# A change to a kernel

A Trainium2 kernel in raw Bass for eight cores. Each change is traced through the code before it is run; then its result is given, and at the end why.

## The inputs

From the reference program:

~~~python
kernel_name = 'mk_hybrid_d1_jaxref_r8_1bf10c'
~~~

The reference program's inputs, by name, type and shape, before any split over the cores:

~~~text
L0_attn_a_x: float32 [4, 1024, 128]
L0_attn_a_W_kv: float32 [128, 32]
L0_attn_a_g_kv: float32 [32]
L0_attn_a_W_kdec: float32 [32, 128]
L0_attn_a_W_vdec: float32 [32, 128]
L0_attn_a_W_q: float32 [128, 64]
L0_attn_a_W_qdec: float32 [64, 128]
L0_attn_a_W_krope: float32 [128, 512]
L0_attn_a_W_qrope: float32 [64, 512]
L0_attn_a_W_o: float32 [128, 128]
L0_attn_b_time_decay: float32 [128]
L0_attn_b_time_first: float32 [128]
L0_attn_b_time_mix: float32 [128]
L0_attn_b_Wk: float32 [128, 128]
L0_attn_b_Wv: float32 [128, 128]
L0_attn_b_Wr: float32 [128, 128]
L0_attn_b_Wo: float32 [128, 128]
L0_ffn_W1: float32 [512, 128]
L0_ffn_b1: float32 [512]
L0_ffn_W2: float32 [128, 512]
L0_ffn_b2: float32 [128]
~~~

## The kernel

This version passes the check below. Parts that the changes do not touch are left out, as marked.

~~~python
import numpy as np
from concourse import mybir
from contextlib import ExitStack
F32 = mybir.dt.float32
F32R = mybir.dt.float32r
BF16 = mybir.dt.bfloat16
ALU = mybir.AluOpType
ACT = mybir.ActivationFunctionType
AX = mybir.AxisListType
NCORES, NBATCH = 8, 4
PER_BATCH = NCORES // NBATCH
P = 128
T, C = 1024, 128
NB = T // P
H = T // 2
HB = H // P
Q = 256
QB = Q // P
NCHUNK = T // Q
NHEAD, HD, ROPE = 16, 8, 32
QR, KVR = 64, 32
G, HG = 4, 4
GW = HG * HD
SCALE = float(1.0 / np.sqrt(np.float32(HD + ROPE)))
RMS_EPS, LN_EPS = 1e-6, 1e-5
NEVER = -3.0e38
HIDDEN = -1.0e30
# ... lines 28 to 33 stand in the diff
VROW = NHEAD * VS + VW - VS + 1
# ... lines 35 to 41 stand in the diff
GROUPS = list(range(G - 1, -1, -1))
STAGES = [(c, g) for c in range(NCHUNK) for g in GROUPS]
NSTAGE = len(STAGES)
STEPS = [(s, j, p) for s, (c, g) in enumerate(STAGES) for j in range(QB * (c + 1)) for p in range(HG // 2)]
NSTEP = len(STEPS)
FIRST_STEP = [STEPS.index((s, 0, 0)) for s in range(NSTAGE)] + [NSTEP]
PIECES = [(s, h, i, k) for s, (c, g) in enumerate(STAGES) for h in range(HG)
          for i in range(QB * c, QB * (c + 1)) for k in range(i // HB + 1)]
NPIECE = len(PIECES)
PIECE_END = [max(n for n, x in enumerate(PIECES) if x[0] == s) + 1 for s in range(NSTAGE)]
# ... lines 52 to 58 stand in the diff
    for name, w in widths.items():
        at[name] = slice(start, start + w)
# ... lines 61 to 69 stand in the diff
JOBS = dict(
    ln=dict(ln=0, ln_apply=3), turn=dict(turn=0, turned=1),
    qT=dict(qT=0, qT_copy=1), kv=dict(kv=0, kv_mean=1), kvT=dict(kv_scale=0, kvT=1, kvT_copy=2),
    content=dict(content=0, content_high=1, content_low=2), v=dict(v=0, v_copy=1), out=dict(out=0, normalise=2),
    heads=dict(heads=0, heads_copy=1), project=dict(project=0, project_add=2),
# ... lines 75 to 90 left out
def rows(u):
    return [("raw", u), ("swapped", u)]
def products(u):
    return [("raw_mul", u), ("swapped_mul", u)]
def make_order():
    at = {n: [] for n in range(NSTEP)}
    def put(n, *tasks):
        for task in tasks:
            for job, behind in jobs_of(task):
                at[min(n + behind, NSTEP - 1)].append(job)
    order = []
    done, turned, split = 0, -1, -1
    def pieces_to(n):
        nonlocal done, turned, split
        while done < min(n, NPIECE):
            order.append(("piece", done))
            done += 1
# ... lines 108 to 142 stand in the diff
        put(end + 3, ("out", s))
        if s % G == G - 1:
# ... lines 145 to 150 stand in the diff
        for tasks, long in ((ffn(u, 1), FFN_STEPS), (rwkv(u), RWKV_STEPS)):
            for task, behind in tasks:
                put(n + behind, task)
# ... lines 154 to 168 stand in the diff
    order += [("gelu_table",)] + straight(ffn(2, 1)[:2]) + [("mlp", 2, 1), ("ffn_out", 2, 1), ("mlp", 1, 2), ("ffn_add", 2, 1)]
    order += straight(rwkv(2)[:4]) + [("rr", 2), ("tanh", 2), ("ffn_out", 1, 2), *straight(rwkv(2)[4:5]), ("ratio", 2), ("ffn_add", 1, 2),
# ... lines 171 to 173 left out
    for job in order:
# ... lines 175 to 179 left out
        else:
# ... lines 181 to 187 stand in the diff
    where, had, before = {}, [0] * NSHARED, None
    holds, open_ = [None] * NSHARED, range(NSHARED)
    last_use = [-1] * NSHARED
    order, emitted = [], set()
    def emit(job):
        nonlocal open_, before
        if job in emitted:
            return
        if job[0] in READ_BY:
# ... lines 197 to 207 left out
            where[job] = (bank, had[bank])
# ... lines 209 to 215 stand in the diff
        order.append(job)
        emitted.add(job)
    for job in jobs:
# ... lines 219 to 225 left out
def ln_rows(name):
    if name.startswith("pro"):
        k = int(name[-1])
# ... lines 229 to 235 stand in the diff
        def sem(name):
            return ctx.enter_context(nc.semaphore(name))
        def under(*buffers):
            with ExitStack() as place:
                return [place.enter_context(nc.sbuf_tensor(name, shape, F32))[:] for name, *shape in buffers]
        hid, xf_even, xf_odd, kmin, ek, kv, w12_sb, above, below, w_own, w_former, wk0, wk, er, mixed = under(
            ("hid", P, NF, H), ("xf_even", P, H), ("xf_odd", P, Q), ("kmin", P, H), ("ek", P, H), ("kv", P, H), ("w12_sb", P, 2, FF),
            ("above", P, FF), ("below", P, FF), ("w_own", P, 3 * C), ("w_former", P, 3 * C),
            ("wk0", P, Q), ("wk", P, Q), ("er", P, Q), ("mixed", P, Q))
        xf = [xf_even, xf_odd]
        w1, w2 = w12_sb[:, 0, :], w12_sb[:, 1, :]
        q_stack = [sb("q0", [P, NHEAD, H], F32R), sb("q1", [P, NHEAD, H], F32R)]
        k_stack = [sb(f"k{i}", [P, NHEAD, H], F32R) for i in range(2)]
# ... lines 249 to 254 stand in the diff
        flag = consts[:, CONST_AT["flag"]]
        ident_b = sb("ident_b", [P, P], BF16)
        future_rows = sb("future_rows", [P, P], BF16)
        future_strip = sb("future_strip", [P, H])
# ... lines 259 to 263 left out
        w_qrope = w_early[Q0:P, EARLY_AT["w_qrope"]]
# ... lines 265 to 268 left out
        xn = sb("xn", [P, HB, C])
        stats = sb("stats", [P, HB, 6])
        mv = sb("mv", [P, HB, 2])
# ... lines 272 to 288 stand in the diff
        m_high = sb("m_high", [2 * HG * QB, P], F32R)
        m_parts = [sb(f"m_parts{i}", [2 * HG * QB, P], F32R) for i in range(2)]
# ... lines 291 to 303 left out
        b1_col = w_late[:, LATE_AT["b1"]]
# ... lines 305 to 312 stand in the diff
        b_ps = [bank(f"b_ps{i}") for i in range(B_RING)]
        acc = bank("acc")
# ... lines 315 to 323 stand in the diff
        pool_set = sem("pool_set")
        full_ = [sem(f"full{i}") for i in range(NSHARED)]
        read_ = [sem(f"read{i}") for i in range(NSHARED)]
        ln_step = sem("ln_step")
        rstd_ready = sem("rstd_ready")
# ... lines 329 to 335 stand in the diff
        col_step, mix_ready, abs_ready = sem("col_step"), sem("mix_ready"), sem("abs_ready")
        scale_step, tern_step = sem("scale_step"), sem("tern_step")
        edge_moved, exp_done = sem("edge_moved"), sem("exp_done")
        state_set, scanned = sem("state_set"), sem("scanned")
        wk0_ready, wk_ready, num_ready, sig_ready = sem("wk0_ready"), sem("wk_ready"), sem("num_ready"), sem("sig_ready")
        rec_ready, gated, mixed_ready = sem("rec_ready"), sem("gated"), sem("mixed_ready")
        stored = sem("stored")
        def full(eng, *use):
            b, n = WHERE[use]
            eng.wait_ge(full_[b], n)
            return shared[b]
        def read(eng, *use):
            b, n = WHERE[use]
            eng.wait_ge(read_[b], n)
# ... lines 350 to 356 stand in the diff
                eng.wait_ge(x_in[int(kind[-1])], 16)
# ... lines 358 to 361 left out
            elif kind.startswith("rwkv"):
                read(eng, "ffn_out", int(u), 1)
# ... lines 364 to 370 stand in the diff
            def take(*use):
                b, n = WHERE[use]
                if n == BEFORE[b] + 1 and b >= PAIRS:
                    pe.wait_ge(probs_ready, NSTEP)
                elif n == BEFORE[b] + 1 and b >= SHARED:
                    pe.wait_ge(max_done, NPIECE)
                elif n > 1:
                    pe.wait_ge(read_[b], n - 1)
                return shared[b]
            def give(ins, *use):
                ins.then_inc(full_[WHERE[use][0]], 1)
# ... lines 382 to 391 left out
                give(nc.tensor.matmul(ps[Q0:P, :], w_q, xT[k], start=True, stop=True), "qT", k)
# ... lines 393 to 410 left out
                give(nc.tensor.matmul(ps[:, :], w, qkvT[k][rows, :], start=True, stop=True), "content", k, x_)
            def values_of(k):
                read(pe, "kvT", k)
                ps = take("v", k)
                for i in range(HB):
                    ins = nc.tensor.matmul(ps[:, i * P:(i + 1) * P], qkvT[k][0:KVR, i * P:(i + 1) * P], w_vdec,
                                           start=True, stop=True)
                give(ins, "v", k)
# ... lines 419 to 440 stand in the diff
                    pe.wait_ge(read_[SHARED + n], BEFORE[SHARED + n])
# ... lines 442 to 449 left out
                give(nc.tensor.transpose(ps[0:2 * HG * QB, 0:P], joined[:, s % 2, :], ident), "maximum", s)
            def step(n):
                s, j, p = STEPS[n]
                c, g = STAGES[s]
                if n == FIRST_STEP[s]:
                    pe.wait_ge(m_in[s % 2], 16 * QB * (s // 2 + 1))
                if n >= B_RING:
                    pe.wait_ge(probs_ready, n - B_RING + 1)
                elif BEFORE[PAIRS + n] > 0:
                    pe.wait_ge(read_[PAIRS + n], BEFORE[PAIRS + n])
                ps = b_ps[n % B_RING]
                diagonal = j - QB * c
                for hh in range(2):
                    h = HG * g + 2 * p + hh
                    ins = nc.tensor.matmul(ps[:, hh * Q:(hh + 1) * Q], k_stack[j // HB][0:NROW, h, j % HB * P:(j % HB + 1) * P],
                                           q_stack[c * Q // H][0:NROW, h, c * Q % H:c * Q % H + Q], start=(hh == 0 or diagonal < 0), stop=diagonal < 0)
                if diagonal >= 0:
                    blocks = ps[:, :].rearrange("p (h q) -> p h q", h=2)[:, :, diagonal * P:(diagonal + 1) * P]
                    ins = nc.tensor.matmul(blocks, ident_b[:], future_rows[:].unsqueeze(1).broadcast_to([P, 2, P]),
                                           start=False, stop=True)
                ins.then_inc(b_full, 1)
# ... lines 471 to 547 left out
            for kind, *at in ORDER:
# ... lines 549 to 560 left out
                elif kind == "v":
# ... lines 562 to 567 stand in the diff
                    piece(*at)
# ... lines 569 to 591 left out
        def _(act):
            def turn(name):
                n = ln_rows(name).stop - ln_rows(name).start
# ... lines 595 to 600 stand in the diff
                    if n >= 2:
                        full(act, "hidden", *FFNS[n - 2], NF - 1)
                    freed(nc.scalar.activation(xf[n % 2][:, 0:W], ps[:, 0:W], ACT.Copy), "turn", name)
                else:
# ... lines 605 to 608 left out
                    else:
                        last = xw[u - 1][:, widths[u - 1]:widths[u - 1] + 1]
                        read(act, "turn", f"rwkv_{u - 1}")
                        nc.scalar.activation(xw[u][:, 0:1], last, ACT.Copy,
                                             scale=flag if u == 1 else 1.0).then_inc(edge_moved, 1)
# ... lines 614 to 616 left out
            def take_kv(k):
                ps = full(act, "kvT", k)
# ... lines 619 to 626 stand in the diff
                    act.wait_ge(pool_set, 4)
                ps = full(act, "v", k)
                dst = v_all[:, k * HB:(k + 1) * HB, 0:NHEAD * VS].rearrange("p i (h d) -> p i h d", d=VS)[:, :, :, 0:HD]
                src = ps[:, :].rearrange("p (i h d) -> p i h d", i=HB, d=HD)
                for i in range(HB):
# ... lines 632 to 649 stand in the diff
                src, dst = b_ps[n % B_RING], probs[:, n % P_RING, :]
                if j == QB * c + 1:
                    src = src[:, :].rearrange("p (h q) -> p h q", h=2)[:, :, P:Q]
                    dst = dst.rearrange("p (h q) -> p h q", h=2)[:, :, P:Q]
                else:
                    src = src[:, :]
                nc.scalar.activation(dst, src, ACT.Exp, scale=SCALE).then_inc(probs_ready, 1)
# ... lines 657 to 691 left out
            def rates():
                act.wait_ge(late_in, 16)
                nc.scalar.activation(rate[:], w_late[:, LATE_AT["decay"]], ACT.Exp).then_inc(col_step, 1)
                act.wait_ge(col_step, 1)
# ... lines 696 to 703 stand in the diff
            for kind, *at in ORDER:
# ... lines 705 to 712 left out
                elif kind == "v_copy":
# ... lines 714 to 720 stand in the diff
                elif kind == "acc":
# ... lines 722 to 733 left out
        def _(dve):
# ... lines 735 to 748 left out
            def apply(name):
# ... lines 750 to 758 left out
                ins.then_inc(ln_step, 1)
            def latent_kv(k):
                ps = full(dve, "kv", k)
                if k > 0:
# ... lines 763 to 771 stand in the diff
                dve.wait_ge(kv_power, k + 1)
# ... lines 773 to 802 stand in the diff
                width = min(P * (i + 1), H * (kh + 1)) - kh * H
# ... lines 804 to 884 left out
            def ratio(u):
                W = widths[u]
                dve.wait_ge(scanned, 2 * u + 2)
                nc.vector.scalar_tensor_tensor(num, kv[:, 0:W], first_w[:, 0:1], skv[u][:, 0:W], ALU.mult, ALU.add).then_inc(num_ready, 1)
# ... lines 889 to 891 left out
                dve.wait_ge(gated, u)
# ... lines 893 to 909 stand in the diff
                    scale_kv(*at)
# ... lines 911 to 914 left out
                elif kind == "swapped_mul":
# ... lines 916 to 923 stand in the diff
                    join(*at)
# ... lines 925 to 948 left out
        def _(pool):
# ... lines 950 to 954 left out
            def kv_root(half):
# ... lines 956 to 965 stand in the diff
                nc.gpsimd.tensor_scalar(unmix[:], mix_col, -1.0, 1.0, ALU.mult, ALU.add).then_inc(mix_ready, 1)
                pool.wait_ge(mix_ready, 1)
                w = w_late[:, LATE_AT["wk"].start:LATE_AT["wr"].stop]
                nc.gpsimd.tensor_scalar(w_own, w, mix_col, None, ALU.mult).then_inc(mix_ready, 1)
                nc.gpsimd.tensor_scalar(w_former, w, unmix[:, 0:1], None, ALU.mult).then_inc(mix_ready, 1)
# ... lines 971 to 974 left out
                    def step(k, ins):
                        ins.then_inc(tern_step, 1)
                        pool.wait_ge(tern_step, 5 * m + k)
# ... lines 978 to 989 left out
            def gate(u):
                read(pool, "rr", u)
                nc.gpsimd.tensor_scalar(er, er, 0.5, 0.5, ALU.mult, ALU.add).then_inc(sig_ready, 1)
                pool.wait_ge(sig_ready, u)
                pool.wait_ge(num_ready, u)
                nc.gpsimd.tensor_tensor(num, num, er, ALU.mult).then_inc(gated, 1)
            def flag_rows():
                for half in range(2):
                    pool.dma_start(k_stack[half][FLAG_ROW:NROW, :, :], k_rows[:, half].bitcast(F32R)).then_inc(rows_in, 16)
                    row = q_stack[half][FLAG_ROW:FLAG_ROW + 1, :, :]
                    pool.dma_start(row, q_row[:, half].bitcast(F32R)).then_inc(rows_in, 16)
            nc.gpsimd.memset(ones[:], 1.0).then_inc(pool_set, 1)
            nc.gpsimd.memset(half_neg[:], -0.5).then_inc(pool_set, 1)
            nc.gpsimd.memset(eps_col[:], K_EPS).then_inc(pool_set, 1)
            nc.gpsimd.memset(v_all[:], 1.0).then_inc(pool_set, 1)
            pool.wait_ge(pool_set, 3)
            for kind, *at in ORDER:
# ... lines 1007 to 1010 left out
                elif kind == "kv_mean":
# ... lines 1012 to 1017 stand in the diff
                    ternary()
                elif kind == "scan" and at[0] > 0:
                    weight_sum(*at)
                elif kind == "ratio":
# ... lines 1022 to 1042 stand in the diff
                for i in range(QB):
                    at = c * Q % H + i * P
# ... lines 1045 to 1050 stand in the diff
            def store(u):
                start, n = UNITS[u]
                read(sp, "ffn_out", u, 2)
# ... lines 1054 to 1067 stand in the diff
                    store(*at)
            sp.wait_ge(stored, 16 * 2)
def rope_tables(first):
    inv_freq = 1.0 / 10000.0 ** (np.arange(0, ROPE, 2, dtype=np.float32) / ROPE)
    freqs = np.outer(np.arange(T, dtype=np.float32), inv_freq)
    emb = np.concatenate([freqs, freqs], -1).astype(np.float32)
# ... lines 1074 to 1084 stand in the diff
    less = np.full((2, NHEAD, H), -1.0)
    return np.stack([hide, less, less]).astype(np.float32), np.stack([suffix, prefix])[None].astype(np.float32)
def at_rows(a, start):
    blank = lambda n: np.zeros((n, a.shape[1]), a.dtype)
    return np.concatenate([blank(start), a, blank(P - start - a.shape[0])], 0)
def by_number(w, d, heads):
    return w.reshape(w.shape[0], -1, heads, d).transpose(0, 1, 3, 2).reshape(w.shape)
# ... lines 1092 to 1094 left out
def kernel(L0_attn_a_x, L0_attn_a_W_kv, L0_attn_a_g_kv, L0_attn_a_W_kdec, L0_attn_a_W_vdec, L0_attn_a_W_q, L0_attn_a_W_qdec,
# ... lines 1096 to 1098 left out
    import concourse.bacc as bacc
    from concourse.bass_utils import run_bass_kernel_spmd
# ... lines 1101 to 1107 stand in the diff
                            host(L0_attn_a_W_o)], 1)
    late = np.concatenate([host(w).T for w in (L0_attn_b_Wk, L0_attn_b_Wv, L0_attn_b_Wr, L0_attn_b_Wo)]
# ... lines 1110 to 1114 left out
    same = {"early": np.ascontiguousarray(early), "late": np.ascontiguousarray(late),
            "w12": np.ascontiguousarray(np.stack([w1, w2], 1))}
    in_maps = []
    for core in range(NCORES):
        b, half = divmod(core, PER_BATCH)
        first = half == 0
# ... lines 1121 to 1129 stand in the diff
    r = run_bass_kernel_spmd(nc, in_maps, core_ids=list(range(NCORES)))
    y = np.empty((NBATCH, T, C), np.float32)
    for core in range(NCORES):
        b, half = divmod(core, PER_BATCH)
        y[b, half * H:(half + 1) * H] = r.results[core]["out"].transpose(1, 0, 2).reshape(H, C)
    return y
~~~

## The check

Each version is built for the chip and then run in the instruction-level simulator with its race detector on. The run must end, and the outputs must be finite and agree with the reference within bounds. A version can fail by a data race, a semaphore race, a deadlock, NaN or inf, wrong values, a read of memory that it has not written, or a refusal by the build. The simulator fills memory that was never written with NaN and refuses most reads of bytes that still belong to an earlier tile. The race detector takes semaphore waits and drains, with what follows from them, as order. Queue order serves between TensorE's matmuls and transposes, except in the row-tile case below; on another engine it does not order a compute instruction's write after an earlier compute instruction's read, whatever the distance. It also counts as data races, when nothing orders them, two engines on one PSUM bank and 32-partition quadrant, reads included; two matmuls from different row tiles of one tiling mode into one bank and quadrant; and two Pool instructions in which different Q7 cores both read or both write the same 16 partitions, the cores being counted from each operand's start partition. A wait on an engine's compute instruction covers its earlier compute instructions. Most reads of SBUF or PSUM bytes last written under another tensor's name are refused, padding included.

## Change 1, to the kernel above

~~~diff
--- before.py
+++ after.py
@@ -28,6 +28,8 @@
 Q_LOW, K_HIGH, Q_HIGH, K_LOW = range(4)
 HIGH, LOW = (Q_HIGH, K_HIGH), (Q_LOW, K_LOW)
 NTERM = 3 * (HD + ROPE)
+PICK_AT = (2, 0), (1, 3)
+N_PICK = (4 * HG + 2) * ROPE
 FLAG_ROW, M_ROW, NROW = NTERM, NTERM + 1, NTERM + 3
 VS = HD + 1
 VW = 32
@@ -35,7 +37,9 @@
 FF = 4 * C
 NF = FF // P
 K_CLAMP, K_EPS = 60.0, 1e-16
-SHARED, A_RING, B_RING, P_RING, T_RING = 3, 2, 2, 6, 3
+SHARED, A_RING, B_RING, P_RING = 3, 2, 2, 6
+NUNIT, MOVED = 4 * G, 2 * G
+ACT_HEADS = 3
 PAIRS = SHARED + A_RING
 NSHARED = PAIRS + B_RING
 Q0 = P - QR
@@ -52,7 +56,7 @@
 UNITS = [(0, HB), (HB, QB), (HB + QB, QB)]
 RW = P + P // 2
 EARLY = dict(w_kv=KVR, w_q=QR, w_dec=P, w_vdec=P, w_qrope=G * RW, w_krope=G * RW, w_o=C)
-CONST = dict(ident=P, future=P, future_t=P, low_mask=1, flag=1, g=1)
+CONST = dict(ident=P, future_t=P, low_mask=1, flag=1, g=1)
 LATE = dict(wk=C, wv=C, wr=C, wo=C, b1=NF, decay=1, first=1, mix=1, b2=C)
 def columns(widths):
     at, start = {}, 0
@@ -61,9 +65,10 @@
         start += w
     return at, start
 EARLY_AT, N_EARLY = columns(EARLY)
+N_FIRST = EARLY_AT["w_qrope"].start
 CONST_AT, N_CONST = columns(CONST)
 LATE_AT, N_LATE = columns(LATE)
-NPLACE = 6
+NTERMS = 3
 LEAD = 12
 TURN_BEHIND = 2
 SPLIT_BEHIND = 2
@@ -108,35 +113,40 @@
             if done in PIECE_END:
                 order.append(("join", PIECE_END.index(done)))
             if done >= PIECE_END[turned + 1] + TURN_BEHIND or done == NPIECE:
-                turned += 1
-                order.append(("maximum", turned))
+                settle("maximum")
             if split < turned and (done >= PIECE_END[split + 1] + TURN_BEHIND + SPLIT_BEHIND or done == NPIECE):
-                split += 1
-                order.append(("split", split))
+                settle("split")
+    def settle(kind):
+        nonlocal turned, split
+        if kind == "maximum" and turned + 1 < NSTAGE and done >= PIECE_END[turned + 1]:
+            turned += 1
+            order.append(("maximum", turned))
+        elif kind == "split" and split < turned:
+            split += 1
+            order.append(("split", split))
+    def tick(t, *early):
+        out = rows(t) if t < NUNIT and t not in early else []
+        if t > 0:
+            out += [("high", t - 1), ("low", t - 1)]
+        if t < NUNIT:
+            out += products(t)
+        for u in early:
+            out += rows(u) if u > t else []
+        if 0 < t <= MOVED:
+            for h in range(HG):
+                out += [("restack", t - 1, h), ("stacked", t - 1, h)]
+        elif t > MOVED:
+            out.append(("fill", t - 1))
+        return out
     order += straight([(("ln", "pro0"), 0)]) + [
-        ("flag_rows",), ("turn", "pro0"), ("turned", "pro0"), ("qT", 0), ("kv", 0), ("qT_copy", 0), ("kv_mean", 0),
-        *rows(0), *rows(1), *products(0), ("kv_scale", 0), ("kvT", 0), *products(1), ("high", 0), ("low", 0), ("kvT_copy", 0),
-        *rows(2), ("content", 0, 0), ("content", 0, 1), ("content_high", 0, 0), ("high", 1), ("low", 1), ("fill", 0),
-        ("content_high", 0, 1), *products(2), ("content_low", 0, 0), ("content_low", 0, 1), *rows(3),
-        *rows(4), ("masks",), ("v", 0), ("v_copy", 0), ("ln", "pro1")]
-    between = {3: [("ln_apply", "pro1")], 4: [("turn", "pro1"), ("turned", "pro1")], 5: [("qT", 1), ("kv", 1), ("qT_copy", 1), ("kv_mean", 1)],
-               7: [("kv_scale", 1), ("kvT", 1), ("kvT_copy", 1)], 8: [("content", 1, 0), ("content_high", 1, 0)],
-               9: [("content_low", 1, 0), ("content", 1, 1), ("content_high", 1, 1)], 10: [("content_low", 1, 1), ("v", 1), ("v_copy", 1)],
-               11: [("content_fill", 1)]}
-    for u in range(3, 16):
-        order += products(u) + [("high", u - 1), ("low", u - 2)]
-        if u % 2:
-            order.append(("fill", u // 2 - 1))
-        if u == 4:
-            order.append(("content_fill", 0))
-        order += between.get(u, [])
-        if u == 12:
-            order.append(("maxima",))
-        if u + 2 < 16:
-            order += rows(u + 2)
-        if u >= 13:
-            pieces_to(4 * (u - 12))
-    order += [("high", 15), ("low", 14), ("low", 15), ("fill", 7), ("setup",)]
+        ("flag_rows",), ("turn", "pro0"), ("turned", "pro0"), ("kv", 0), ("kv_mean", 0), ("qT", 0), ("qT_copy", 0),
+        *rows(0), ("raw_mul", 0), ("kv_scale", 0), ("kvT", 0), ("swapped_mul", 0), ("kvT_copy", 0), *rows(1),
+        ("content", 0, 1), ("content", 0, 0), ("content_high", 0, 1), ("content_high", 0, 0), ("content_low", 0, 1),
+        ("content_low", 0, 0), ("content_fill",), *tick(1, 1, 2), ("maxima",), *tick(2, 2, 3), ("v", 0), ("v_copy", 0)]
+    pieces_to(PIECE_END[0] // 2)
+    order += tick(3, 3)
+    pieces_to(PIECE_END[0])
+    order.append(("pairs",))
     for s, (c, g) in enumerate(STAGES[:-1]):
         end = FIRST_STEP[s + 1]
         put(end + 2, ("acc", s))
@@ -145,6 +155,8 @@
             put(end + 6, ("heads", c))
             put(end + 8, ("project", c))
     n = FIRST_STEP[8] + 2
+    put(n - 12, ("late_load",))
+    put(n - 2, ("rates",))
     put(n, ("ternary_load",), ("mix_weights",))
     put(n + 6, ("ternary",))
     for u, n in ((0, FIRST_STEP[8] + 24), (1, FIRST_STEP[12] + 12)):
@@ -154,15 +166,44 @@
             n += long
     for task, behind in ffn(1, 2)[:2]:
         put(n - 1 + behind, task)
-    for n, (s, j, p) in enumerate(STEPS):
+    half_one = {
+        2: ([("ln", "pro1")], []),
+        3: ([("ln_apply", "pro1")], [("turn", "pro1"), ("turned", "pro1"), ("kv", 1), ("kv_mean", 1), ("qT", 1), ("qT_copy", 1)]),
+        4: ([("kv_scale", 1), ("kvT", 1), ("kvT_copy", 1)],
+            [("content", 1, 1), ("content_high", 1, 1), ("content_low", 1, 1), ("content", 1, 0), ("content_high", 1, 0), ("content_low", 1, 0)]),
+        5: ([("v", 1), ("v_copy", 1)], [])}
+    for t in range(2 * (G + 2), NUNIT + 1):
+        at[FIRST_STEP[G] + 1 + 5 * (t - 2 * (G + 2))] += tick(t)
+    def step(n):
+        order.extend(at[n])
+        order.append(("step", n))
+        if n % 2 == 1 and n > 1:
+            order.append(("values", (n - 3) // 2))
+    for k in range(2, G + 2):
+        s = k - 2
+        begin, end = half_one[k]
+        settle("maximum")
+        order += tick(2 * k)
+        settle("split")
+        order += begin
+        pieces_to(PIECE_END[s] + HG)
+        order += tick(2 * k + 1)
+        if k == 2:
+            order.append(("setup",))
+        for n in range(FIRST_STEP[s], FIRST_STEP[s + 1]):
+            step(n)
+            pieces_to(min(PIECE_END[s] + HG + 2 * (n - FIRST_STEP[s] + 1), PIECE_END[s + 1]))
+        order += end
+    settle("maximum")
+    pieces_to(PIECE_END[G] + HG)
+    settle("split")
+    for n in range(FIRST_STEP[G], NSTEP):
+        s = STEPS[n][0]
         steps = FIRST_STEP[s + 1] - FIRST_STEP[s]
         local = n - FIRST_STEP[s]
         more = PIECE_END[s + 1] - PIECE_END[s] if s + 1 < NSTAGE else 0
-        pieces_to(PIECE_END[s] + LEAD + more * local // steps)
-        order += at[n]
-        order.append(("step", n))
-        if n % 2 == 1 and n > 1:
-            order.append(("values", (n - 3) // 2))
+        pieces_to(min(PIECE_END[s] + LEAD + more * local // steps, done + 3 if s == G else NPIECE))
+        step(n)
     last = NSTAGE - 1
     order += [("values", NSTEP // 2 - 1), ("steps_done",)]
     order += straight([((kind, at_), 0) for kind, at_ in (("acc", last), ("out", last), ("heads", NCHUNK - 1), ("project", NCHUNK - 1))])
@@ -181,7 +222,7 @@
             spread.append(job)
     return spread
 READ_BY = dict(
-    raw="raw_mul", swapped="swapped_mul", turn="turned", qT="qT_copy", kv="kv_mean", kvT="kvT_copy", content="content_low",
+    raw="raw_mul", swapped="swapped_mul", restack="stacked", turn="turned", qT="qT_copy", kv="kv_mean", kvT="kvT_copy", content="content_low",
     v="v_copy", maximum="split", out="normalise", heads="heads_copy", project="project_add", abs_sum="scales", hidden="gelu",
     ffn_out="ffn_add", rk="clamp", rv="kv_mul", rr="tanh", rwkv_out="rwkv_add")
 def place(jobs):
@@ -209,7 +250,7 @@
             holds[bank], last_use[bank] = job, len(order)
         elif job[0] == "maxima":
             open_, before = [*range(SHARED), *range(PAIRS, NSHARED)], list(had)
-        elif job[0] == "setup":
+        elif job[0] == "pairs":
             open_, before[PAIRS:] = range(SHARED), had[PAIRS:]
         elif job[0] == "steps_done":
             open_ = range(NSHARED)
@@ -229,7 +270,7 @@
         return slice(k * HB, (k + 1) * HB)
     start, n = UNITS[int(name[-1])]
     return slice(start, start + n)
-def build_program(nc, x, rope_table, k_rows, q_row, const, early, late, w12, out):
+def build_program(nc, x, rope_table, k_rows, q_row, const, future, head_picks, early, late, w12, out):
     with ExitStack() as ctx:
         def sb(name, shape, dt=F32):
             return ctx.enter_context(nc.sbuf_tensor(name, shape, dt))
@@ -249,6 +290,9 @@
         table = sb("table", [P, 2, T])
         consts = sb("consts", [P, N_CONST])
         w_early = sb("w_early", [P, N_EARLY])
+        (picks,) = under(("picks", P, N_PICK))
+        with nc.sbuf_tensor("pick", [P, N_PICK], F32R) as place:
+            pick = place[:]
         w_late = sb("w_late", [P, N_LATE])
         ident = consts[:, CONST_AT["ident"]]
         low_mask = consts[0:2 * HG * QB, CONST_AT["low_mask"]]
@@ -272,17 +316,17 @@
         var_eps = sb("var_eps", [P, HB])
         rstd = sb("rstd", [P, HB])
         half_neg = sb("half_neg", [P, HB])
-        oT, heads, headsT = under(("oT", P, Q), ("heads", P, QB, C), ("headsT", P, Q))
-        prefix_xT = sb("prefix_xT", [P, H])
+        oT, heads, headsT = (sb(n, [P, Q])[:] for n in ("oT", "heads", "headsT"))
+        heads = heads.rearrange("p (i c) -> p i c", i=QB)
         qkvT = [sb(f"qkvT{k}", [P, H])[:] for k in range(2)]
         probs = sb("probs", [P, P_RING, 2 * Q])
         kvn = sb("kvn", [P, HB, KVR])
-        kv_square = sb("kv_square", [P, HB, KVR])
+        kv_square = xn[:, :, 0:KVR]
         kv_sum, kv_mean, kv_rms = (sb(n, [P, HB]) for n in ("kv_sum", "kv_mean", "kv_rms"))
         cont = sb("cont", [P, 4, H], F32R)
-        rope = [sb(f"rope{i}", [P, 4, H], F32R) for i in range(2)]
-        turned_by, swapped = probs[:, 0:T_RING, :], probs[:, T_RING:T_RING + 2, :]
-        xT = [prefix_xT[:], probs[:, T_RING + 2, :]]
+        (rope_f,) = under(("rope_f", P, 8, H))
+        rope = sb("rope", [P, 8, H], F32R)
+        xT = [rope_f[:, 6, :], qkvT[0]]
         v_all = sb("v_all", [P, NB, VROW])
         mx = sb("mx", [P, 2, HG * QB])
         joined = sb("joined", [P, 2, 2 * HG * QB])
@@ -305,8 +349,8 @@
         b2_row = w_late[0:1, LATE_AT["b2"]]
         mix_col = w_late[:, LATE_AT["mix"]]
         w_out = w_late[:, LATE_AT["wo"]]
-        rate, decay, first_w, unmix, eps_col, table_col = (
-            sb(n, [P, 1]) for n in ("rate", "decay", "first_w", "unmix", "eps_col", "table_col"))
+        small = sb("small", [P, 6])
+        rate, decay, first_w, unmix, eps_col, table_col = (small[:, n:n + 1] for n in range(6))
         def bank(name):
             return ctx.enter_context(nc.psum_tensor(name, [P, H], F32))
         a_ps = [bank(f"a_ps{i}") for i in range(A_RING)]
@@ -315,9 +359,10 @@
         shared = [bank(f"shared{i}") for i in range(SHARED)] + a_ps + b_ps
         x_in = [sem(f"x{k}_in") for k in range(2)]
         const_in, early_in, late_in, w12_in = sem("const_in"), sem("early_in"), sem("late_in"), sem("w12_in")
-        table_in, rows_in = sem("table_in"), sem("rows_in")
-        cont_in = [sem(f"cont{k}_in") for k in range(2)]
-        fill_in = [sem(f"fill{f}_in") for f in range(2 * G)]
+        table_in, rows_in = [sem(f"table{k}_in") for k in range(2)], sem("rows_in")
+        early_rope_in, mask_in, picks_in = sem("early_rope_in"), sem("mask_in"), sem("picks_in")
+        cont_in = [sem(f"cont{g}_in") for g in range(G)]
+        fill_in = {u: sem(f"fill{u}_in") for u in range(MOVED, NUNIT)}
         m_in = [sem(f"m{i}_in") for i in range(2)]
         masks_ready = sem("masks_ready")
         set_up = sem("set_up")
@@ -329,7 +374,7 @@
         kv_step, kv_power = sem("kv_step"), sem("kv_power")
         cont_rounded = sem("cont_rounded")
         rope_added, rope_rounded = sem("rope_added"), sem("rope_rounded")
-        rope_low = [sem(f"rope_low{i}") for i in range(T_RING)]
+        rope_low = sem("rope_low")
         a_full, max_done, max_joined, max_rounded = sem("a_full"), sem("max_done"), sem("max_joined"), sem("max_rounded")
         b_full, probs_ready, pv_done = sem("b_full"), sem("probs_ready"), sem("pv_done")
         acc_out, rsum_ready = sem("acc_out"), sem("rsum_ready")
@@ -350,7 +395,28 @@
         def freed(ins, *use):
             ins.then_inc(read_[WHERE[use][0]], 1)
         def rope_unit(u):
-            return u // (2 * G), GROUPS[u // 2 % G], u % 2
+            return u // (2 * G), GROUPS[u // 2 % G], 1 - u % 2
+        def rope_slot(u):
+            return u % 3 if u < MOVED else u % 4
+        def rope_parts(u):
+            slot = rope_slot(u)
+            return rope[:, 2 * slot, :], rope[:, 2 * slot + 1, :]
+        def rope_plain(u):
+            slot = rope_slot(u)
+            return rope_f[:, 2 * slot, :], rope_f[:, 2 * slot + 1, :]
+        def content_rows(half, g, x_):
+            stack = (q_stack if x_ == 0 else k_stack)[half]
+            for n, part in enumerate((Q_HIGH, Q_HIGH, Q_LOW) if x_ == 0 else (K_HIGH, K_LOW, K_HIGH)):
+                start = NTERMS * ROPE + HD * n
+                yield (stack[start:start + HD, HG * g:HG * (g + 1), :].bitcast(F32),
+                       cont[HG * HD * g:HG * HD * (g + 1), part, :].bitcast(F32))
+        def slot_free(eng, u):
+            if 3 <= u < MOVED:
+                full(eng, "restack", u - 3, HG - 1)
+            elif MOVED <= u < MOVED + 3:
+                full(eng, "restack", (6, 7, 5)[u - MOVED], HG - 1)
+            elif u >= MOVED + 4:
+                eng.wait_ge(fill_in[u - 4], 16 * 2 * NTERMS)
         def x_ready(eng, name):
             kind, _, u = name.partition("_")
             if kind.startswith("pro"):
@@ -364,7 +430,7 @@
             else:
                 read(eng, "rwkv_out", int(u))
         def low_made(eng, u):
-            eng.wait_ge(rope_low[u % T_RING], u // T_RING + 1)
+            eng.wait_ge(rope_low, u + 1)
         block = ctx.enter_context(nc.Block())
         @block.tensor
         def _(pe):
@@ -419,22 +485,38 @@
             def rope_rows(kind, u):
                 k, g, x_ = rope_unit(u)
                 read(pe, "qT" if x_ == 0 else "turn", k if x_ == 0 else f"pro{k}")
+                if u == 0 and kind == "raw":
+                    pe.wait_ge(early_rope_in, 16)
                 w, src = (w_qrope, qkvT[k][Q0:P, :]) if x_ == 0 else (w_krope, xT[k])
                 ps = take(kind, u)
                 start = g * RW + (P // 2 if kind == "swapped" else 0)
                 give(nc.tensor.matmul(ps[:, :], w[:, start:start + P], src, start=True, stop=True), kind, u)
+            def restack(u, h):
+                k, g, x_ = rope_unit(u)
+                if u == 0 and h == 0:
+                    pe.wait_ge(picks_in, 16)
+                if h == 0:
+                    low_made(pe, u)
+                ps = take("restack", u, h)
+                high, low = rope_parts(u)
+                for n, part in enumerate((high, low)):
+                    start = (4 * h + PICK_AT[x_][n]) * ROPE
+                    ins = nc.tensor.matmul(ps[0:3 * ROPE, :], pick[:, start:start + 3 * ROPE], part, start=n == 0, stop=n == 1)
+                give(ins, "restack", u, h)
             def piece(n):
                 s, h, i, kh = PIECES[n]
                 c, g = STAGES[s]
                 if n == 0:
                     pe.wait_ge(rows_in, 16 * 4)
-                    pe.wait_ge(cont_in[0], 16 * NPLACE)
                 if n == 0 or PIECES[n - 1][0] != s:
                     if c == 0:
-                        pe.wait_ge(fill_in[s], 16 * NPLACE)
+                        pe.wait_ge(cont_in[g], 16 * 2 * NTERMS)
                     elif c == NCHUNK // 2:
-                        pe.wait_ge(fill_in[s - G], 16 * NPLACE)
-                        pe.wait_ge(cont_in[1], 16 * NPLACE)
+                        for u in (MOVED + 2 * (s - 2 * G), MOVED + 2 * (s - 2 * G) + 1):
+                            pe.wait_ge(fill_in[u], 16 * 2 * NTERMS)
+                if c == 0 and i == 0:
+                    for u in (2 * s, 2 * s + 1):
+                        read(pe, "restack", u, h)
                 if n >= A_RING:
                     pe.wait_ge(max_done, n - A_RING + 1)
                 elif BEFORE[SHARED + n] > 0:
@@ -562,6 +644,8 @@
                     values_of(*at)
                 elif kind in ("raw", "swapped"):
                     rope_rows(kind, *at)
+                elif kind == "restack":
+                    restack(*at)
                 elif kind == "setup":
                     pe.wait_ge(masks_ready, 2)
                 elif kind == "piece":
@@ -595,6 +679,8 @@
                 W = n * P
                 ps = full(act, "turn", name)
                 if name.startswith("pro"):
+                    if name == "pro1":
+                        full(act, "swapped", MOVED - 1)
                     freed(nc.scalar.activation(xT[int(name[-1])], ps[:, :], ACT.Copy), "turn", name)
                 elif name.startswith("ffn"):
                     n = FFNS.index((int(name[-1]), int(name[3])))
@@ -619,8 +705,9 @@
                 freed(nc.scalar.activation(qkvT[k][0:KVR, :], ps[0:KVR, :], ACT.Copy, scale=g_col), "kvT", k)
             def content_high(k, x_):
                 ps = full(act, "content", k, x_)
-                if k == 1 and x_ == 0:
-                    act.wait_ge(cont_in[0], 16 * NPLACE)
+                if k == 1 and x_ == 1:
+                    for g in range(G):
+                        act.wait_ge(cont_in[g], 16 * 2 * NTERMS)
                 nc.scalar.activation(cont[:, HIGH[x_], :], ps[:, :], ACT.Copy).then_inc(cont_rounded, 1)
             def set_v(k):
                 if k == 0:
@@ -632,18 +719,17 @@
                     ins = nc.scalar.activation(dst[:, i], src[:, i], ACT.Copy)
                 freed(ins, "v", k)
             def rope_high(u):
+                high, low = rope_parts(u)[0], rope_plain(u)[1]
+                act.wait_ge(rope_added, u + 1)
+                nc.scalar.activation(high, low, ACT.Copy).then_inc(rope_rounded, 1)
+            def stacked(u, h):
                 k, g, x_ = rope_unit(u)
-                f = u // 2
-                act.wait_ge(rope_added, u + 1)
-                if f >= 2:
-                    act.wait_ge(fill_in[f - 2], 16 * NPLACE)
-                nc.scalar.activation(rope[f % 2][:, HIGH[x_], :], turned_by[:, u % T_RING, :], ACT.Copy).then_inc(rope_rounded, 1)
+                ps = full(act, "restack", u, h)
+                dst = (q_stack if x_ == 0 else k_stack)[k][0:3 * ROPE, HG * g + h, :]
+                freed(nc.scalar.activation(dst, ps[0:3 * ROPE, :], ACT.Copy), "restack", u, h)
             def step(n):
                 s, j, p = STEPS[n]
                 c, g = STAGES[s]
-                if n == 0:
-                    for u in range(4 * G - T_RING, 4 * G):
-                        low_made(act, u)
                 act.wait_ge(b_full, n + 1)
                 if n >= P_RING:
                     act.wait_ge(pv_done, (n - P_RING) // 2 + 1)
@@ -696,8 +782,10 @@
                 nc.scalar.activation(decay[:], rate[:], ACT.Exp, scale=-1.0).then_inc(col_step, 1)
                 nc.scalar.activation(first_w[:], w_late[:, LATE_AT["first"]], ACT.Exp).then_inc(col_step, 1)
             act.dma_start(consts[:], const).then_inc(const_in, 16)
-            act.dma_start(w_early[:], early).then_inc(early_in, 16)
-            act.dma_start(w_late[:], late).then_inc(late_in, 16)
+            act.dma_start(w_early[:, 0:N_FIRST], early[:, 0:N_FIRST]).then_inc(early_in, 16)
+            act.dma_start(w_early[:, N_FIRST:N_EARLY], early[:, N_FIRST:N_EARLY]).then_inc(early_rope_in, 16)
+            act.dma_start(future_strip[:, H - P:H], future).then_inc(mask_in, 16)
+            act.dma_start(picks, head_picks).then_inc(picks_in, 16)
             act.wait_ge(const_in, 16)
             nc.scalar.activation(ident_b[:], ident, ACT.Copy).then_inc(masks_ready, 1)
             nc.scalar.activation(future_rows[:], consts[:, CONST_AT["future_t"]], ACT.Copy).then_inc(masks_ready, 1)
@@ -714,7 +802,9 @@
                     set_v(*at)
                 elif kind == "high":
                     rope_high(*at)
-                elif kind == "setup":
+                elif kind == "stacked" and at[1] < ACT_HEADS:
+                    stacked(*at)
+                elif kind == "rates":
                     rates()
                 elif kind == "step":
                     step(*at)
@@ -763,9 +853,9 @@
                     full(dve, "kvT", k - 1)
                 freed(nc.vector.tensor_copy(kvn[:].rearrange("p i r -> p (i r)"), ps[:, 0:HB * KVR]), "kv", k)
                 read(dve, "kv", k)
-                nc.vector.tensor_tensor(kv_square[:], kvn[:], kvn[:], ALU.mult).then_inc(kv_step, 1)
+                nc.vector.tensor_tensor(kv_square, kvn[:], kvn[:], ALU.mult).then_inc(kv_step, 1)
                 dve.wait_ge(kv_step, 4 * k + 1)
-                nc.vector.tensor_reduce(kv_sum[:], kv_square[:], AX.X, ALU.add).then_inc(kv_step, 1)
+                nc.vector.tensor_reduce(kv_sum[:], kv_square, AX.X, ALU.add).then_inc(kv_step, 1)
                 dve.wait_ge(kv_step, 4 * k + 2)
                 nc.vector.tensor_scalar(kv_mean[:], kv_sum[:], 1.0 / KVR, RMS_EPS, ALU.mult, ALU.add).then_inc(kv_step, 1)
             def scale_kv(k):
@@ -773,30 +863,32 @@
                 nc.vector.tensor_tensor(kvn[:], kvn[:], kv_rms[:].unsqueeze(2).broadcast_to([P, HB, KVR]),
                                         ALU.mult).then_inc(kv_step, 1)
             def content_low(k, x_):
-                dve.wait_ge(cont_rounded, 2 * k + x_ + 1)
+                dve.wait_ge(cont_rounded, 2 * k + 2 - x_)
                 ps = full(dve, "content", k, x_)
                 freed(nc.vector.tensor_tensor(cont[:, LOW[x_], :], ps[:, :], cont[:, HIGH[x_], :].bitcast(F32),
                                               ALU.subtract), "content", k, x_)
             def raw_product(u):
                 cols = slice(u // (2 * G) * H, (u // (2 * G) + 1) * H)
-                if u == 0:
-                    dve.wait_ge(table_in, 16)
+                if u % MOVED == 0:
+                    dve.wait_ge(table_in[u // MOVED], 16)
                 ps = full(dve, "raw", u)
-                if u >= T_RING:
-                    low_made(dve, u - T_RING)
-                freed(nc.vector.tensor_tensor(turned_by[:, u % T_RING, :], ps[:, :], table[:, 0, cols], ALU.mult), "raw", u)
+                slot_free(dve, u)
+                high, low = rope_plain(u)
+                freed(nc.vector.tensor_tensor(low, ps[:, :], table[:, 0, cols], ALU.mult), "raw", u)
             def swapped_product(u):
                 cols = slice(u // (2 * G) * H, (u // (2 * G) + 1) * H)
                 ps = full(dve, "swapped", u)
-                if u > 1:
-                    dve.wait_ge(rope_added, u - 1)
-                freed(nc.vector.tensor_tensor(swapped[:, u % 2, :], ps[:, :], table[:, 1, cols], ALU.mult), "swapped", u)
+                high, low = rope_plain(u)
+                freed(nc.vector.tensor_tensor(high, ps[:, :], table[:, 1, cols], ALU.mult), "swapped", u)
             def rope_rest(u):
+                (high, low), (high_f, low_f) = rope_parts(u), rope_plain(u)
+                dve.wait_ge(rope_rounded, u + 1)
+                nc.vector.tensor_tensor(low, low_f, high_f, ALU.subtract).then_inc(rope_low, 1)
+            def stacked(u, h):
                 k, g, x_ = rope_unit(u)
-                parts = rope[u // 2 % 2]
-                dve.wait_ge(rope_rounded, u + 1)
-                nc.vector.tensor_tensor(parts[:, LOW[x_], :], turned_by[:, u % T_RING, :], parts[:, HIGH[x_], :].bitcast(F32),
-                                        ALU.subtract).then_inc(rope_low[u % T_RING], 1)
+                ps = full(dve, "restack", u, h)
+                dst = (q_stack if x_ == 0 else k_stack)[k][0:3 * ROPE, HG * g + h, :]
+                freed(nc.vector.tensor_copy(dst, ps[0:3 * ROPE, :]), "restack", u, h)
             def piece(n):
                 s, h, i, kh = PIECES[n]
                 c, g = STAGES[s]
@@ -893,17 +985,12 @@
                 if u > 1:
                     full(dve, "rwkv_out", u - 1)
                 nc.vector.tensor_tensor(mixed, num, wk, ALU.mult).then_inc(mixed_ready, 1)
-            def masks():
-                dve.wait_ge(const_in, 16)
-                nc.vector.tensor_copy(future_strip[:, H - P:H], consts[:, CONST_AT["future"]]).then_inc(set_up, 1)
             nc.vector.memset(future_strip[:, 0:H - P], 0.0).then_inc(set_up, 1)
             for kind, *at in ORDER:
                 if kind == "ln":
                     layer_norm(*at)
                 elif kind == "ln_apply":
                     apply(*at)
-                elif kind == "masks":
-                    masks()
                 elif kind == "kv_mean":
                     latent_kv(*at)
                 elif kind == "kv_scale":
@@ -916,8 +1003,11 @@
                     swapped_product(*at)
                 elif kind == "low":
                     rope_rest(*at)
+                elif kind == "stacked" and at[1] >= ACT_HEADS:
+                    stacked(*at)
                 elif kind == "maxima":
-                    dve.wait_ge(set_up, 2)
+                    dve.wait_ge(set_up, 1)
+                    dve.wait_ge(mask_in, 16)
                 elif kind == "piece":
                     piece(*at)
                 elif kind == "join":
@@ -956,10 +1046,23 @@
                 pool.wait_ge(kv_step, 4 * half + 3)
                 nc.gpsimd.tensor_tensor(kv_rms[:], kv_mean[:], half_neg[:], ALU.pow).then_inc(kv_power, 1)
             def rope_sum(u):
-                t = turned_by[:, u % T_RING, :]
+                high, low = rope_plain(u)
                 read(pool, "raw", u)
                 read(pool, "swapped", u)
-                nc.gpsimd.tensor_tensor(t, t, swapped[:, u % 2, :], ALU.add).then_inc(rope_added, 1)
+                nc.gpsimd.tensor_tensor(low, low, high, ALU.add).then_inc(rope_added, 1)
+            def fill(u):
+                half, g, x_ = rope_unit(u)
+                low_made(pool, u)
+                high, low = rope_parts(u)
+                dst = (q_stack if x_ == 0 else k_stack)[half]
+                for n, part in enumerate((high, high, low) if x_ == 0 else (low, high, high)):
+                    rows = dst[ROPE * n:ROPE * (n + 1), HG * g:HG * (g + 1), :]
+                    pool.dma_start(rows.bitcast(F32), part.bitcast(F32)).then_inc(fill_in[u], 16)
+                if u == MOVED:
+                    for x in range(2):
+                        read(pool, "content", half, x)
+                for rows, part in content_rows(half, g, x_):
+                    pool.dma_start(rows, part).then_inc(fill_in[u], 16)
             def mix_weights():
                 pool.wait_ge(b_full, FIRST_STEP[G * NCHUNK // 2])
                 pool.wait_ge(late_in, 16)
@@ -1012,6 +1115,8 @@
                     kv_root(*at)
                 elif kind == "swapped_mul":
                     rope_sum(*at)
+                elif kind == "fill":
+                    fill(*at)
                 elif kind == "mix_weights":
                     mix_weights()
                 elif kind == "scales":
@@ -1022,21 +1127,13 @@
                     gate(*at)
         @block.sync
         def _(sp):
-            def stack(half, heads_, parts, start, d, landed):
-                for n, (a, b) in enumerate(((Q_HIGH, K_HIGH), (Q_HIGH, K_LOW), (Q_LOW, K_HIGH))):
-                    rows = slice(start + d * n, start + d * (n + 1))
-                    sp.dma_start(q_stack[half][rows, heads_, :].bitcast(F32), parts[:, a, :].bitcast(F32)).then_inc(landed, 16)
-                    sp.dma_start(k_stack[half][rows, heads_, :].bitcast(F32), parts[:, b, :].bitcast(F32)).then_inc(landed, 16)
-            def fill(f):
-                half, g = f // G, GROUPS[f % G]
-                low_made(sp, 2 * f)
-                low_made(sp, 2 * f + 1)
-                heads_ = slice(HG * g, HG * (g + 1))
-                stack(half, heads_, rope[f % 2][:], 0, ROPE, fill_in[f])
-            def content_fill(half):
+            def content_fill():
                 for x_ in range(2):
-                    read(sp, "content", half, x_)
-                stack(half, slice(0, NHEAD), cont[:], 3 * ROPE, HD, cont_in[half])
+                    read(sp, "content", 0, x_)
+                for g in GROUPS:
+                    for x_ in range(2):
+                        for rows, part in content_rows(0, g, x_):
+                            sp.dma_start(rows, part).then_inc(cont_in[g], 16)
             def maximum(s):
                 c, g = STAGES[s]
                 read(sp, "maximum", s)
@@ -1045,6 +1142,9 @@
                     dst = q_stack[c * Q // H][M_ROW:M_ROW + 2, HG * g:HG * (g + 1), at:at + P]
                     src = m_parts[s % 2][i * 2 * HG:(i + 1) * 2 * HG, :]
                     sp.dma_start(dst.bitcast(F32), src.bitcast(F32)).then_inc(m_in[s % 2], 16)
+            def late_load():
+                full(sp, "restack", MOVED - 1, HG - 1)
+                sp.dma_start(w_late[:], late).then_inc(late_in, 16)
             def ternary_load():
                 sp.wait_ge(b_full, FIRST_STEP[G * NCHUNK // 2])
                 sp.dma_start(w12_sb, w12).then_inc(w12_in, 16)
@@ -1054,14 +1154,15 @@
                 sp.dma_start(out[:, start - HB:start - HB + n, :], xs[:, start:start + n, :]).then_inc(stored, 16)
             for k in range(2):
                 sp.dma_start(xs[:, k * HB:(k + 1) * HB, :], x[:, k * HB:(k + 1) * HB, :]).then_inc(x_in[k], 16)
-            sp.dma_start(table[:], rope_table).then_inc(table_in, 16)
+                cols = slice(k * H, (k + 1) * H)
+                sp.dma_start(table[:, :, cols], rope_table[:, :, cols]).then_inc(table_in[k], 16)
             for kind, *at in ORDER:
-                if kind == "fill":
-                    fill(*at)
-                elif kind == "content_fill":
+                if kind == "content_fill":
                     content_fill(*at)
                 elif kind == "split":
                     maximum(*at)
+                elif kind == "late_load":
+                    late_load()
                 elif kind == "ternary_load":
                     ternary_load()
                 elif kind == "store":
@@ -1074,11 +1175,16 @@
     sign = np.where(np.arange(ROPE) < ROPE // 2, -1.0, 1.0).astype(np.float32)[:, None]
     whole = np.stack([np.repeat(np.cos(emb).T, HG, 0), np.repeat(np.sin(emb).T * sign, HG, 0)], 1).astype(np.float32)
     return whole if not first else np.concatenate([whole[:, :, 0:H], whole[:, :, 0:H]], 2)
+def future_mask():
+    return np.where(np.arange(P)[None, :] > np.arange(P)[:, None], NEVER, 0.0).astype(np.float32)
+def head_picks():
+    one = by_number(np.eye(P), HG, ROPE).reshape(P, HG, 1, ROPE)
+    zero = np.zeros((P, HG, 2, ROPE))
+    return np.concatenate([np.concatenate([zero, one, one], 2).reshape(P, -1), zero[:, 0].reshape(P, -1)], 1).astype(np.float32)
 def constants(first, g_kv):
-    future = np.where(np.arange(P)[None, :] > np.arange(P)[:, None], NEVER, 0.0)
     low_mask = np.where(np.arange(P) // HG % 2 == 0, 0.0, -1.0)[:, None]
     flag = np.full((P, 1), 0.0 if first else 1.0)
-    return np.concatenate([np.eye(P), future, future.T, low_mask, flag, at_rows(g_kv, 0)], 1).astype(np.float32)
+    return np.concatenate([np.eye(P), future_mask().T, low_mask, flag, at_rows(g_kv, 0)], 1).astype(np.float32)
 def stack_rows(first):
     prefix, suffix = np.ones((NHEAD, H)), np.zeros((NHEAD, H))
     hide = np.stack([prefix * (HIDDEN if first else 0.0), suffix])
@@ -1101,7 +1207,7 @@
     host = lambda a: np.asarray(a)
     col = lambda a: np.asarray(a).reshape(-1, 1)
     x = host(L0_attn_a_x)
-    q_dec, k_dec = (by_number(host(w), HD, NHEAD) for w in (L0_attn_a_W_qdec, L0_attn_a_W_kdec))
+    q_dec, k_dec = (by_number(host(w), HD, HG) for w in (L0_attn_a_W_qdec, L0_attn_a_W_kdec))
     w_dec = np.concatenate([at_rows(k_dec, 0)[0:Q0], q_dec], 0)
     early = np.concatenate([host(L0_attn_a_W_kv), host(L0_attn_a_W_q), w_dec, at_rows(host(L0_attn_a_W_vdec), 0),
                             at_rows(rope_weights(host(L0_attn_a_W_qrope)), Q0), rope_weights(host(L0_attn_a_W_krope)),
@@ -1121,9 +1227,9 @@
         rows = np.concatenate([x[b, 0:H], x[b, half * H:(half + 1) * H]], 0)
         k_rows, q_row = stack_rows(first)
         in_maps.append({"x": np.ascontiguousarray(rows.reshape(NB, P, C).transpose(1, 0, 2)), "rope_table": rope_tables(first),
-                        "k_rows": k_rows, "q_row": q_row, "const": constants(first, col(L0_attn_a_g_kv)), **same})
+                        "k_rows": k_rows, "q_row": q_row, "const": constants(first, col(L0_attn_a_g_kv)), "future": future_mask(), "head_picks": head_picks(), **same})
     nc = bacc.Bacc("TRN2", target_bir_lowering=False, num_devices=NCORES)
-    names = ("x", "rope_table", "k_rows", "q_row", "const", "early", "late", "w12")
+    names = ("x", "rope_table", "k_rows", "q_row", "const", "future", "head_picks", "early", "late", "w12")
     aps = [nc.dram_tensor(n, in_maps[0][n].shape, F32, kind="ExternalInput").ap() for n in names]
     out = nc.dram_tensor("out", (P, HB, C), F32, kind="ExternalOutput").ap()
     build_program(nc, *aps, out)
~~~

### Trace

1. Hunks in order.
- Constants: `PICK_AT`, `N_PICK`, `MOVED = 8`, `NUNIT = 16`, `NTERMS`; `T_RING` and `NPLACE` go; `future` leaves the constants.
- `make_order`: the prologue becomes `tick`s interleaved with pieces and steps; `late_load` and `rates` move.
- `READ_BY` and `place`: new shared-bank user `restack`; `pairs` replaces `setup` as the bank boundary.
- SBUF: `picks` (F32) and `pick` (F32R) under `w_late`; `rope_f` (F32) under `rope` (F32R); `xT`, `kv_square`, `oT`, `heads`, `headsT` and the small columns move.
- Semaphores: `table_in`, `cont_in`, `fill_in`, `rope_low` reshaped; `early_rope_in`, `mask_in`, `picks_in` added.
- PE: `restack` matmuls; piece waits change. ACT and DVE: `stacked` copies; rope arithmetic goes through two names.
- Pool: `fill` DMAs. SP: `content_fill`, `late_load`, split table loads.
- Host: head-grouped weights, `head_picks`, `future_mask`.

2. Unit indices and counts. `rope_unit(0)` is (0, 3, 1), a key unit; unit 1 is the query; unit 15 is (1, 0, 0). `content_rows` yields 3 pairs per (g, x_), so `content_fill` gives each `cont_in[g]` 6 × 16, which equals `16 * 2 * NTERMS`. `fill(u)` issues 3 rope and 3 content DMAs, also 96. Both agree with their waits.

3. Is `pick` indexed within its width? `N_PICK = (4*4+2)*32 = 576`. The greatest start is (4·3+3)·32 = 480, and 480+96 = 576. For a key, `PICK_AT[1] = (1, 3)`: with blocks zero, zero, one, one, start 1 selects (zero, one, one), matching low, high, high after the high part contributes; start 3 gives (one, then the next head's zero, zero), or the closing zero columns for h = 3. That puts the low part first, as `fill` does with `(low, high, high)`. For a query, start 2 gives one, one, zero, and start 0 gives zero, zero, one. The values are right.

4. Does the rope ring reuse bytes early? For u below 8 the slot is u % 3, and unit 3 waits `full(eng, "restack", u - 3, HG - 1)`. Units 8, 9, 10 take slots 0, 1, 2, last held by 6, 7, 5, as `(6, 7, 5)` says. Unit 11 takes slot 3, whose high half is `xT[0]`; DVE writes it only after `full(dve, "swapped", u)`, a later PE instruction than every prefix read. Unit 12 waits `fill_in[8]` at 96. The restack itself follows `low_made`, which follows ACT's and Pool's reads, so the ring closes.

5. Could `xT[1] = qkvT[0]` overwrite a live operand? The last half-zero rope unit is 7, a query that reads `qkvT[0]`. ACT's `full(act, "swapped", MOVED - 1)` waits for its second matmul, and values and content of half 0 are earlier on PE. This closes.

6. Can `fill(8)` block Pool for ever? `tick(9)` emits it after `products(9)`, before the steps of k = 4, and `read(pool, "content", half, x)` needs the content jobs at the end of k = 4. Half 1's `kv_mean`, and with it Pool's root, comes at the end of k = 3; `swapped_mul` 9 also precedes the fill. Content needs only PE, ACT and DVE, whose steps up to there use half 0. No cycle shows in the printed lines.

7. `late_load` overwrites the selector bytes through `w_late`. `full(sp, "restack", MOVED - 1, HG - 1)` waits for the last restack, after all reads of `pick`. `w_late` is 647 words and `pick` 576, so the selector lies wholly under it. Space growth is small: 3 KiB for `oT`, `heads` and `headsT`, against removal of `prefix_xT` and `kv_square`.

8. Who writes `pick`? The allocation is `(picks,) = under(("picks", P, N_PICK))`, then `with nc.sbuf_tensor("pick", [P, N_PICK], F32R) as place`. Both blocks are left at once, so the two are successive tensors meant for one address. The only printed write is `act.dma_start(picks, head_picks).then_inc(picks_in, 16)`, under the name `picks`. The only read is `pick[:, start:start + 3 * ROPE]` in `restack`, under the name `pick`. `pe.wait_ge(picks_in, 16)` orders the two in time, but does nothing about the name. No instruction in the diff writes `pick`. The check says most reads of bytes last written under another tensor's name are refused. The read follows that write with no intervening write under `pick`.

9. Is the same thing present in the rope chain, possibly earlier? `raw_product(0)` writes `rope_f[:, 1, :]` and `swapped_product(0)` writes `rope_f[:, 0, :]`; Pool adds under the same name. ACT's `rope_high` reads `rope_plain(u)[1]`, still written as `rope_f`, and writes `rope_parts(u)[0]`, that is `rope[:, 0, :]`, over the bytes of `rope_f[:, 0, :]`.
Then `rope_rest` waits `rope_rounded` and executes `nc.vector.tensor_tensor(low, low_f, high_f, ALU.subtract)`. Its `high_f` is `rope_f[:, 0, :]`, whose bytes were last written by ACT as `rope`. So this too is a cross-name read, on unit 0, and `restack(0, 0)` depends on it through `low_made(pe, u)`. It comes first. The arithmetic would be correct by address, since the rounded high part is what must be subtracted; the fault is one of ownership alone.

10. Might the two names not share an address? Then `pick` would have no writer at all and `high_f` would hold the swapped product, with `pick` read unwritten. That also ends as a read of bytes nobody wrote under that name. No printed line rescues either layout.

11. Remaining places. `kv_square` in `xn` is written after `full(dve, "kv", k)`, which follows the transposes of `xn`. `future_strip`'s two parts are awaited by `set_up` 1 and `mask_in` 16. `stacked` on ACT and DVE splits h at `ACT_HEADS = 3`, covering 0 to 3 once each. Rows 0 to 95 come from restack, 96 to 119 from content, 120 from the flag, 121 and 122 from the maxima: `NROW` 123 is filled. Nothing here fails earlier.

12. Weighing. The semaphore and ring checks close where visible. Two reads cross tensor names on every schedule: `high_f` in `rope_rest(0)`, then `pick` in `restack(0, 0)`. Both occur in the first ticks, before any output. The forecast is a refused read at the first of these. The residual doubt is whether the refusal applies to an exactly overlaid tensor, and the check's wording gives no exception.

Verdict before the run: it reads memory that it has not written, or goes out of bounds (chance of passing: 23 in 100).

### Result

The version read memory that it had not written, or went out of bounds.

~~~text
RuntimeError: Attempt to read data for sbuf tensor rope_f (id: 53) accessed memory that's potentially conflicting with
  - rope (line 276, 
~~~

## Trying a fix

Step 9 found it: rope_f (id: 53) is high_f in rope_rest, and rope, line 276 before the message is cut, owns those bytes since rope_high. The read must use rope. Step 8's slip is mended too: Pool loads pick directly, as flag_rows loads F32R rows.

~~~diff
--- before.py
+++ after.py
@@ -291,5 +291,4 @@
         consts = sb("consts", [P, N_CONST])
         w_early = sb("w_early", [P, N_EARLY])
-        (picks,) = under(("picks", P, N_PICK))
         with nc.sbuf_tensor("pick", [P, N_PICK], F32R) as place:
             pick = place[:]
@@ -786,5 +785,4 @@
             act.dma_start(w_early[:, N_FIRST:N_EARLY], early[:, N_FIRST:N_EARLY]).then_inc(early_rope_in, 16)
             act.dma_start(future_strip[:, H - P:H], future).then_inc(mask_in, 16)
-            act.dma_start(picks, head_picks).then_inc(picks_in, 16)
             act.wait_ge(const_in, 16)
             nc.scalar.activation(ident_b[:], ident, ACT.Copy).then_inc(masks_ready, 1)
@@ -882,7 +880,7 @@
                 freed(nc.vector.tensor_tensor(high, ps[:, :], table[:, 1, cols], ALU.mult), "swapped", u)
             def rope_rest(u):
-                (high, low), (high_f, low_f) = rope_parts(u), rope_plain(u)
+                (high, low), low_f = rope_parts(u), rope_plain(u)[1]
                 dve.wait_ge(rope_rounded, u + 1)
-                nc.vector.tensor_tensor(low, low_f, high_f, ALU.subtract).then_inc(rope_low, 1)
+                nc.vector.tensor_tensor(low, low_f, high.bitcast(F32), ALU.subtract).then_inc(rope_low, 1)
             def stacked(u, h):
                 k, g, x_ = rope_unit(u)
@@ -1102,4 +1100,5 @@
                     row = q_stack[half][FLAG_ROW:FLAG_ROW + 1, :, :]
                     pool.dma_start(row, q_row[:, half].bitcast(F32R)).then_inc(rows_in, 16)
+                pool.dma_start(pick, head_picks.bitcast(F32R)).then_inc(picks_in, 16)
             nc.gpsimd.memset(ones[:], 1.0).then_inc(pool_set, 1)
             nc.gpsimd.memset(half_neg[:], -0.5).then_inc(pool_set, 1)
~~~

The subtraction now reads the high part as rope and the Pool sum as rope_f, each by its last writer's name. The selector is written and read as pick, and picks_in still reaches 16. No bytes are added, and zeros and ones survive the F32R cast. The risk is a later fault that the first refusal hid, in the bank order, the long fill chain or the moved tensors; those close where printed. Chance of passing: 77 in 100.

The patched version passed the check.

The run shows the check satisfied with both cross-name reads mended; neither hunk was tested alone, and nothing was run on a chip. The `rope_rest` hunk only quiets the check: it reads the same bytes in the same order. The selector hunks change the name, the issuing queue and the dtype of the write, but the same words go to the place that `picks` and `pick` were laid out to share. They do pass an F32R cast, which zeros and ones survive; `head_picks.bitcast(F32R)` only relabels the source. The selector moves from ACT's queue to Pool's, behind the flag rows; the call of `flag_rows` stands in left-out lines. The head of Pool's block would likely serve too.

## Why change 1 failed

The rule is the check's own: most reads of bytes last written under another tensor's name are refused. Before the change the subtraction read `parts[:, HIGH[x_], :].bitcast(F32)`, the name under which ACT had written, and `turned_by` and `swapped` held the products elsewhere. On a chip the failing `rope_rest` would fetch the same rounded bytes, ordered by `rope_rounded`; only the checker objects (not run on a chip).

The trace in hindsight. Steps 8 and 9 found the two cross-name reads, and step 9 put `rope_rest(0)` ahead of `restack(0, 0)`. Step 6 was wrong that half 1's content needs only PE, ACT and DVE: `content_high(1, 1)` waits for `cont_in[g]`, which SP's DMAs in `content_fill` raise. Those wait only for half 0's content, so the step's conclusion stands. Step 11's list of row sources holds only for half 0's queries: half 1's rows 0 to 95 come from the DMAs of `fill`, and the keys' rows 120 to 122 from `k_rows`. Neither slip bears on the failure.

The first result settles step 12's doubt: an exactly overlaid tensor is refused too. It also settles step 10 for `rope`, which does overlap `rope_f`. The `pick` fault of step 8 was never reached in a run, since the patched version mends it together with the first. Step 11's remark on `kv_square` leaned on transposes in left-out lines.

To carry over. Where a change lays one tensor over another, for a dtype or for space, list the last writer's name for each operand of every read, and check that the read uses that name even when the address and the value are right.
